# A change to a kernel

A Trainium2 kernel in raw Bass. Each change is traced through the code before it is run; then its result is given, and at the end why.

## The inputs

From the reference program:

~~~python
kernel_name = 'mk_prb_d1_jaxref_r4_d99979'
_drawn_inputs = setup_inputs
def setup_inputs(seed: int=0):
    np.random.seed(seed)
    _w = jnp.asarray
    def _L0_attn_setup():
        import math
        import jax, jax.numpy as jnp
        import numpy as np
        N_EMBD = 256
        N_HEAD = 16
        HEAD_DIM = N_EMBD // N_HEAD
        def alibi_slopes(n_heads):
            start = 2.0 ** (-2.0 ** (-(math.log2(n_heads) - 3)))
            return np.array([start * start ** i for i in range(n_heads)], dtype=np.float32)
        key = jax.random.key(seed)
        k1, k2, k3 = jax.random.split(key, 3)
        B, T, C = (2, 512, N_EMBD)
        x = jax.random.normal(k1, (B, T, C), dtype=jnp.float32)
        w_attn = jax.random.normal(k2, (3 * C, C), dtype=jnp.float32) * (1.0 / math.sqrt(C))
        w_proj = jax.random.normal(k3, (C, C), dtype=jnp.float32) * (1.0 / math.sqrt(C))
        return {'x': x, 'w_attn': w_attn, 'w_proj': w_proj}
    _L0_attn_in = _L0_attn_setup()
    def _L0_ffn_setup():
        import jax, jax.numpy as jnp
        import numpy as np
        K = 2
        CAP_FACTOR = 1.25
        key = jax.random.key(seed)
        ks = jax.random.split(key, 6)
        B, T, C, H, E = (8, 512, 256, 1024, 8)
        return {'x': jax.random.normal(ks[0], (B, T, C), dtype=jnp.float32), 'Wr': jax.random.normal(ks[1], (C, E), dtype=jnp.float32) * 0.02, 'W1': jax.random.normal(ks[2], (E, C, H), dtype=jnp.float32) * 0.02, 'b1': jax.random.normal(ks[3], (E, H), dtype=jnp.float32) * 0.02, 'W2': jax.random.normal(ks[4], (E, H, C), dtype=jnp.float32) * 0.02, 'b2': jax.random.normal(ks[5], (E, C), dtype=jnp.float32) * 0.02}
    _L0_ffn_in = _L0_ffn_setup()
    _d = {'L0_attn_x': _L0_attn_in['x'], 'L0_attn_w_attn': _L0_attn_in['w_attn'], 'L0_attn_w_proj': _L0_attn_in['w_proj'], 'L0_ffn_Wr': _L0_ffn_in['Wr'], 'L0_ffn_W1': _L0_ffn_in['W1'], 'L0_ffn_b1': _L0_ffn_in['b1'], 'L0_ffn_W2': _L0_ffn_in['W2'], 'L0_ffn_b2': _L0_ffn_in['b2']}
    _x0 = _d['L0_attn_x']
    _d['L0_attn_x'] = jax.random.normal(jax.random.fold_in(jax.random.key(seed), 1), (32, 512, 256), dtype=_x0.dtype)
    del _x0
    return _d
def setup_inputs(seed=0):
    import zlib
    import numpy as np
    out = dict(_drawn_inputs(seed))
    spreads = {}
    factors = {'L0_ffn_b1': 34.903, 'L0_ffn_b2': 8.0}
    for name, (base, spread) in spreads.items():
        noise = np.random.default_rng([zlib.crc32(name.encode()), seed]).standard_normal(out[name].shape)
        drawn = base * np.exp(spread * noise) if base else spread * noise
        out[name] = jnp.asarray(drawn.astype(out[name].dtype))
    for name, factor in factors.items():
        out[name] = (out[name] * factor).astype(out[name].dtype)
    return out
~~~

## The kernel

This version passes the check below. Parts that the changes do not touch are left out, as marked.

~~~python
from contextlib import ExitStack
import concourse.bass as bass
from concourse import mybir
F32 = mybir.dt.float32
F16 = mybir.dt.float16
BF16 = mybir.dt.bfloat16
U32 = mybir.dt.uint32
U16 = mybir.dt.uint16
I32 = mybir.dt.int32
ALU = mybir.AluOpType
ACT = mybir.ActivationFunctionType
AX = mybir.AxisListType
RMAX = bass.bass_isa.ReduceOp.max
P = 128
T, C = 512, 256
NT = T // P
NC = C // P
NH, HD = 16, 16
E, HF = 8, 1024
# ... lines 20 to 29 left out
HPG = 4
NG = NH // HPG
HALF = NH // 2
LEAD = 6
P_OFF = {0: 0, 1: 512, 3: 896, 2: 1024}
P_LEN = 1280
SCORE_UNITS = ((0,), (1, 3), (2,))
NU = len(SCORE_UNITS)
ROW_ALIBI, ROW_MAX = 64, 96
# ... lines 39 to 43 left out
def first_batch(b):
    return isinstance(b, int) and b == 0
def apart(eng):
    eng.nop(nofuse=True)
class Count:
    def __init__(self, before):
        self.before, self.n = before, 0
# ... lines 51 to 53 left out
def attention_phase(nc, top, x, waT, wpT, wr, c_mask, c_kbias, c_ident, c_ident32, c_maskT, xhl_dram, acc_dram,
                    qk_dram, logits, scales):
    NB = x.shape[0]
    x_v = x.rearrange("b (j p) c -> b p j c", p=P)
    with ExitStack() as ctx:
        def sb(name, shape, dt):
            return ctx.enter_context(nc.sbuf_tensor(name, shape, dt))
        def ps(name, shape, dt):
            return ctx.enter_context(nc.psum_tensor(name, shape, dt))
        def sem(name):
            return top.enter_context(nc.semaphore(name))
        def sc(n, lo=0, hi=P):
            return scales[lo:hi, n:n + 1]
        wa32 = sb("wa32", [P, NC, 3 * C], F32)
        wp32 = sb("wp32", [P, NC, C], F32)
        wr32 = sb("wr32", [P, NC, E], F32)
        wa = sb("wa", [P, 2, NC, 3 * C], F16)
        wp = sb("wp", [P, 2, NC, C], F16)
        wrs = sb("wrs", [P, NC, 2, E], F16)
        mask_q = sb("mask_q", [P, T], F32)
        ident = sb("ident", [P, P], F16)
        ident32 = sb("ident32", [P, P], F32)
        identb = sb("identb", [P, P], BF16)
        mask_k = sb("mask_k", [P, P], BF16)
        xin = sb("xin", [P, NT, C], F32)
        stats = sb("stats", [P, NT, 6], F32)
        mv = sb("mv", [P, NT, 2], F32)
        rstd = sb("rstd", [P, 4, NT], F32)
        xs = sb("xs", [P, NT, C], F32)
        xhl = sb("xhl", [P, NT, 2, C], F16)
        xT = sb("xT", [P, 2, NC, T], F16)
# ... lines 85 to 90 stand in the diff
        c_rows = sb("c_rows", [2 * HPG * NT, 2, P], F16)
        probs = sb("probs", [P, 2, HPG, P_LEN], F32)
        y_sums = sb("y_sums", [P, T], F32)
        y_rec = sb("y_rec", [P, NT, HPG], F32)
        y_nrm = sb("y_nrm", [P, NT, C], F32)
        y_hl = sb("y_hl", [P, 2, NT, C], F16)
        yT = sb("yT", [P, 2, NC, T], F16)
        x_res = sb("x_res", [P, NT, C], F32)
        acc = sb("acc", [P, NT, C], F32)
        ps_max = ps("ps_max", [P, 2, T], F32)
        ps_st = ps("ps_st", [P, 2, T], F32)
        ps_y = ps("ps_y", [P, T], F32)
        ps_c = ps("ps_c", [P, T], F32)
        ps_m = ps("ps_m", [P, 2, T], F32)
# ... lines 105 to 109 left out
        s_fill = sem("s_fill")
        s_kb = sem("s_kb")
        with nc.Block() as block:
            @block.sync
            def _(sp):
# ... lines 115 to 120 left out
                sp.wait_ge(s_fill, 3)
# ... lines 122 to 125 left out
            def _(dve):
# ... lines 127 to 149 left out
                dve.tensor_scalar(sc(A_INV), sc(A_POW), X_SCALE, None, ALU.mult).then_inc(s_sc, 1)
# ... lines 151 to 158 left out
                dve.tensor_scalar(sc(KS), sc(SQ), sc(A_INV), None, ALU.mult).then_inc(s_sc, 1)
                dve.wait_ge(s_sc, own.next())
                dve.tensor_scalar(sc(QS), sc(KS), HD ** -0.5, None, ALU.mult).then_inc(s_sc, 1)
# ... lines 162 to 169 left out
                dve.wait_ge(s_fill, 3)
                rows = slice(ROW_ALIBI, ROW_ALIBI + 3)
# ... lines 172 to 174 left out
            def _(pool):
                pool.memset(q_st[:], 0.0).then_inc(s_fill, 1)
                pool.memset(k_st[:], 0.0).then_inc(s_fill, 1)
                pool.wait_ge(s_fill, 2)
                pool.memset(k_st[ROW_MAX:ROW_MAX + 2], ROW_UP).then_inc(s_fill, 1)
                pool.wait_ge(s_fill, 3)
                pool.memset(v_ones[:], 1.0).then_inc(s_fill, 1)
# ... lines 182 to 184 left out
            def _(act):
                act.wait_ge(s_sc, 17)
                act.activation(wa[:, 0], wa32[:], ACT.Copy, scale=sc(A_POW)).then_inc(s_whi, 1)
                act.activation(wp[:, 0], wp32[:], ACT.Copy, scale=sc(P_POW)).then_inc(s_whi, 1)
                for c in range(NC):
                    act.activation(wrs[:, c, 0, :], wr32[:, c, :], ACT.Copy, scale=sc(R_POW)).then_inc(s_whi, 1)
# ... lines 191 to 193 left out
        guess_made = sem("guess_made")
        root_made = sem("root_made")
        xhl_split = sem("xhl_split")
        xhl_stored = sem("xhl_stored")
        t_ready = sem("t_ready")
        xt_hi = sem("xt_hi")
        xt_lo = sem("xt_lo")
        r_ready = sem("r_ready")
        r_kept = sem("r_kept")
        qk_ready = sem("qk_ready")
        qk_hi = sem("qk_hi")
# ... lines 205 to 210 stand in the diff
        m_done = sem("m_done")
        c_split = sem("c_split")
        c_turned = sem("c_turned")
        c_kept = sem("c_kept")
        c_in = [sem(f"c_in{g}") for g in range(NG)]
        st_ready = sem("st_ready")
        exp_done = sem("exp_done")
        pv_ready = sem("pv_ready")
        y_kept = sem("y_kept")
        y_turned = sem("y_turned")
        y_rec_made = sem("y_rec_made")
        y_normed = sem("y_normed")
        y_split = sem("y_split")
        yt_ready = sem("yt_ready")
        yt_hi = sem("yt_hi")
        yt_lo = sem("yt_lo")
        xr_landed = sem("xr_landed")
        p_ready = sem("p_ready")
        p_kept = sem("p_kept")
        acc_stored = sem("acc_stored")
        UNITS = NH * NT
        STU = NH * NU
# ... lines 233 to 243 left out
        with nc.Block() as block:
            @block.sync
            def _(sp):
# ... lines 247 to 250 left out
                def store_xhl(b):
                    sp.wait_ge(xhl_split, 2 * b + 2)
                    sp.dma_start(xhl_dram[b], xhl[:]).then_inc(xhl_stored, 16)
                def store_q(b, h):
                    sp.wait_ge(qk_lo, 4 * b + 2 * h + 1)
# ... lines 256 to 258 left out
                def store_k(b, h):
                    sp.wait_ge(qk_lo, 4 * b + 2 * h + 2)
# ... lines 261 to 263 left out
                def stack_qk(b, g):
                    if not first_batch(b):
                        sp.wait_ge(st_ready, STU * (b - 1) + (g + 1) * HPG * NU)
# ... lines 267 to 269 left out
                    for qk, stack in ((0, q_st), (1, k_st)):
                        rows = qk_dram[b, g // 2, qk].rearrange("n (d h) t -> (n d) h t", h=HALF)
                        sp.dma_start(stack[0:3 * HD, g * HPG:(g + 1) * HPG, :], rows[:, heads, :]
                                     ).then_inc(qk_stacked[g], 16)
                def rows_c(b, g):
                    sp.wait_ge(c_kept, 4 * b + g + 1)
                    for part in range(2):
                        n = HPG * NT
                        sp.dma_start(q_st[ROW_MAX + part:ROW_MAX + part + 1, g * HPG:(g + 1) * HPG, :]
                                     .rearrange("o h (t q) -> o (h t) q", q=P),
                                     c_rows[part * n:(part + 1) * n, g % 2, :]).then_inc(c_in[g], 16)
                def load_res(b):
                    if not first_batch(b):
                        sp.wait_ge(p_kept, 2 * b)
                    sp.dma_start(x_res[:], x_v[b]).then_inc(xr_landed, 16)
                def store_acc(b):
                    for n in range(2):
                        sp.wait_ge(p_kept, 2 * b + n + 1)
# ... lines 288 to 325 left out
                sp.wait_ge(xhl_stored, 16 * NB)
                sp.wait_ge(acc_stored, 32 * NB)
            @block.gpsimd
            def _(pool):
                def root(b):
# ... lines 331 to 333 left out
                    for step in range(4):
# ... lines 335 to 339 left out
                        apart(pool)
# ... lines 341 to 345 left out
                def split_x(b):
                    pool.wait_ge(xs_made, b + 1)
                    if not first_batch(b):
                        pool.wait_ge(t_ready, 2 * b)
                        pool.wait_ge(xhl_stored, 16 * b)
                    apart(pool)
                    pool.tensor_copy(xhl[:, :, 0, :], xs[:]).then_inc(xhl_split, 1)
                    pool.wait_ge(xhl_split, 2 * b + 1)
                    pool.tensor_tensor(xhl[:, :, 1, :], xs[:], xhl[:, :, 0, :], ALU.subtract).then_inc(xhl_split, 1)
                def split_y(b):
                    if not first_batch(b):
                        pool.wait_ge(yt_ready, 2 * b)
                    pool.wait_ge(y_normed, 4 * b + 4)
                    apart(pool)
# ... lines 360 to 366 stand in the diff
                        root(i + 2)
                        split_x(i + 2)
                for b in range(2):
                    root(b)
                    split_x(b)
                run_turns(pool, turn)
                split_y(NB - 1)
            @block.vector
            def _(dve):
                LN_STEPS = 2 * NT + 2
                def statistics(b):
                    dve.wait_ge(x_landed, 16 * (b + 1))
                    for j in range(NT):
                        dve.bn_stats(stats[:, j, :], xin[:, j, :]).then_inc(ln_own, 1)
                def guess(b):
                    own = Count(LN_STEPS * b + NT)
                    dve.wait_ge(ln_own, own.before)
                    apart(dve)
# ... lines 385 to 398 left out
                def scale_x(b):
                    dve.wait_ge(root_made, ROOT_STEPS * (b + 1))
                    if not first_batch(b):
                        dve.wait_ge(xhl_split, 2 * b)
# ... lines 403 to 406 left out
                def keep_xt(b):
                    dve.wait_ge(t_ready, 2 * b + 2)
                    dve.tensor_copy(xT[:, 1], ps_m[:, 1, :].bitcast(F16).rearrange("p (c t) -> p c t", c=NC)
                                    ).then_inc(xt_lo, 1)
                def keep_logits(b):
                    dve.wait_ge(r_ready, b + 1)
                    dve.tensor_reduce(logits[:, b], ps_m[:, 0, 0:NT * 2 * E].rearrange("p (j l e) -> p j e l", j=NT, l=2),
                                      AX.X, ALU.add).then_inc(r_kept, 1)
                def low_qk(b, n):
                    h, qk = n // 2, n % 2
                    dve.wait_ge(qk_hi, 4 * b + n + 1)
                    dve.scalar_tensor_tensor(qk_rows[:, h, qk, 1, :], ps_m[:, 1 - qk, :], sc(KS if qk else QS),
                                             qk_rows[:, h, qk, 0, :], ALU.mult, ALU.subtract).then_inc(qk_lo, 1)
                def maximum(b, h, qt):
                    g, j = h // HPG, h % HPG
                    dve.wait_ge(m_ready, UNITS * b + h * NT + qt + 1)
# ... lines 423 to 428 left out
                def negate(b, g):
                    dve.wait_ge(m_done, UNITS * b + (g + 1) * HPG * NT)
# ... lines 431 to 437 left out
                def normalise(b, g):
                    if g == 0 and not first_batch(b):
                        dve.wait_ge(y_split, 2 * b)
                    dve.wait_ge(y_turned, 4 * b + g + 1)
                    rows = ps_y[:].rearrange("p (t j s d) -> p t j s d", t=NT, j=HPG, s=2)
                    dve.reciprocal(y_rec[:], rows[:, :, :, 1, 0]).then_inc(y_rec_made, 1)
                    dve.wait_ge(y_rec_made, 4 * b + g + 1)
                    dve.scalar_tensor_tensor(
                        y_nrm[:, :, g * HPG * HD:(g + 1) * HPG * HD].rearrange("p t (j d) -> p t j d", j=HPG),
                        rows[:, :, :, 0, :], sc(Y_SC),
                        y_rec[:].rearrange("p t (j o) -> p t j o", o=1).to_broadcast([P, NT, HPG, HD]),
                        ALU.mult, ALU.mult).then_inc(y_normed, 1)
                def keep_yt(b):
                    dve.wait_ge(yt_ready, 2 * b + 2)
                    dve.tensor_copy(yT[:, 1], ps_m[:, 1, :].bitcast(F16).rearrange("p (c t) -> p c t", c=NC)
                                    ).then_inc(yt_lo, 1)
                def add_input(b, n):
                    if n == 0:
                        dve.wait_ge(xr_landed, 16 * (b + 1))
                        if not first_batch(b):
                            dve.wait_ge(acc_stored, 32 * b)
                    dve.wait_ge(p_ready, 2 * b + n + 1)
                    dve.scalar_tensor_tensor(acc[:, 2 * n:2 * n + 2], ps_m[:, 1 - n, :].rearrange("p (j c) -> p j c", c=C),
# ... lines 461 to 488 stand in the diff
                        head = ahead(i, h, front)
                        for qt in range(NT):
                            if qt == 2:
                                between(i, h, first, norm, front)
                            if head:
                                maximum(*head, qt)
                        if head and head[1] % HPG == HPG - 1:
                            negate(head[0], head[1] // HPG)
                statistics(0)
                guess(0)
                scale_x(0)
                statistics(1)
                guess(1)
                keep_xt(0)
                scale_x(1)
                keep_logits(0)
                for n in range(4):
                    low_qk(0, n)
# ... lines 507 to 514 left out
                add_input(NB - 1, 0)
                add_input(NB - 1, 1)
            @block.scalar
            def _(act):
                def keep_xt(b):
                    act.wait_ge(t_ready, 2 * b + 1)
                    act.activation(xT[:, 0], ps_m[:, 0, :].bitcast(F16).rearrange("p (c t) -> p c t", c=NC), ACT.Copy
                                   ).then_inc(xt_hi, 1)
                def keep_yt(b):
                    act.wait_ge(yt_ready, 2 * b + 1)
                    act.activation(yT[:, 0], ps_m[:, 0, :].bitcast(F16).rearrange("p (c t) -> p c t", c=NC), ACT.Copy
                                   ).then_inc(yt_hi, 1)
                def high_qk(b, n):
                    h, qk = n // 2, n % 2
                    act.wait_ge(qk_ready, 4 * b + n + 1)
                    if not first_batch(b):
                        act.wait_ge(qk_stored[h], 64 * b)
                    act.activation(qk_rows[:, h, qk, 0, :], ps_m[:, 1 - qk, :], ACT.Copy, scale=sc(KS if qk else QS)
                                   ).then_inc(qk_hi, 1)
# ... lines 534 to 543 stand in the diff
                        act.wait_ge(c_in[g - 2], 32 * (b + 1))
                    elif not first_batch(b):
                        act.wait_ge(c_in[g + 2], 32 * b)
                    act.activation(c_rows[:, g % 2, :], ps_c[0:2 * HPG * NT, 0:P // 2].bitcast(F16), ACT.Copy
                                   ).then_inc(c_kept, 1)
                def exps(b, h):
                    g, j = h // HPG, h % HPG
                    if j == 0 and (g >= 2 or not first_batch(b)):
                        act.wait_ge(pv_ready, 4 * b + g - 1)
                    for u in range(NU):
                        n = h * NU + u
                        act.wait_ge(st_ready, STU * b + n + 1)
                        size = min(T, P_LEN - u * T)
                        act.activation(probs[:, g % 2, j, u * T:u * T + size], ps_st[:, n % 2, 0:size], ACT.Exp,
                                       scale=sc(S_INV)).then_inc(exp_done, 1)
                def keep_y(b, g):
                    act.wait_ge(pv_ready, 4 * b + g + 1)
                    if g or not first_batch(b):
                        act.wait_ge(y_turned, 4 * b + g)
                    act.activation(y_sums[:], ps_y[:], ACT.Copy).then_inc(y_kept, 1)
                def turn(i, first=False, norm=True, front=True):
                    for h in range(NH):
                        head = ahead(i, h - 1, front)
# ... lines 567 to 654 stand in the diff
                        pe.wait_ge(qk_stacked[h // HPG], 32 * (b + 1))
                    if u >= 2 or not first_batch(b):
                        pe.wait_ge(m_done, UNITS * b + u - 1)
                    n = (qt + 1) * P
                    pe.matmul(ps_max[:, qt % 2, 0:n], q_st[0:K_MAXIMA, h, qt * P:n], k_st[0:K_MAXIMA, h, 0:n],
                              start=True, stop=True).then_inc(m_ready, 1)
                def turn_c(b, g):
                    pe.wait_ge(c_split, 2 * (4 * b + g) + 2)
                    if g >= 1 or not first_batch(b):
                        pe.wait_ge(c_kept, 4 * b + g)
                    pe.transpose(ps_c[0:2 * HPG * NT, 0:P // 2].bitcast(F16),
                                 c_hl[:, g % 2].rearrange("p l n -> p (l n)"), ident[:]).then_inc(c_turned, 1)
                def scores(b, h, u):
                    n = h * NU + u
                    if n % (HPG * NU) == 0:
                        pe.wait_ge(c_in[h // HPG], 32 * (b + 1))
                    if n >= 2 or not first_batch(b):
                        pe.wait_ge(exp_done, STU * b + n - 1)
                    for kt in SCORE_UNITS[u]:
                        at, size = P_OFF[kt] - u * T, T - kt * P
                        pe.matmul(ps_st[:, n % 2, at:at + size], k_st[0:K_SCORES, h, kt * P:(kt + 1) * P],
                                  q_st[0:K_SCORES, h, kt * P:T], start=True, stop=False, skip_group_check=True)
# ... lines 677 to 699 stand in the diff
                        for qt in range(NT):
                            if head:
                                score_maxima(*head, qt)
                            if qt == 0 and head_before and head_before[1] % HPG == HPG - 1:
# ... lines 704 to 751 stand in the diff
    N = NB * NT
    with ExitStack() as ctx:
        def sb(name, shape, dt):
            return ctx.enter_context(nc.sbuf_tensor(name, shape, dt))
        def sem(name):
            return top.enter_context(nc.semaphore(name))
        def sc(n):
            return scales[:, n:n + 1]
        stage = w2s[:].rearrange("p l k e n -> p (l k e n)").bitcast(F32).rearrange("p (e n) -> p e n", e=E)
        RING = 4
        ring = sb("ring", [P, RING, NC * HF], F32)
# ... lines 763 to 766 left out
        brow = sb("brow", [P, NB], F32)
# ... lines 768 to 773 left out
        before = sb("before", [P, NB, NT, E], BF16)
# ... lines 775 to 789 left out
        with nc.Block() as block:
# ... lines 791 to 819 left out
            def _(act):
                act.wait_ge(s_route, 1)
                act.activation(t1[:], t0[:], ACT.Exp, scale=sc(R_INV)).then_inc(s_exp, 1)
                act.wait_ge(s_pow, 1)
                for e in range(E):
                    act.activation(w1s[:, 0, :, e, :], stage[:, e].rearrange("p (c h) -> p c h", c=NC), ACT.Copy,
                                   scale=sc(W1_POW)).then_inc(s_hi, 1)
                act.wait_ge(s_c, 6 * 16)
                act.activation(b1s[:], b1s[:], ACT.Copy, scale=sc(H_POW)).then_inc(s_b1, 1)
                act.wait_ge(s_pow, 2)
                for e in range(E):
# ... lines 831 to 833 left out
                    act.activation(w2s[:, 0, :, e, :], ring[:, e % RING].rearrange("p (k n) -> p k n", k=NM), ACT.Copy,
                                   scale=sc(W2_POW)).then_inc(s_hi, 1)
# ... lines 836 to 847 left out
            def _(dve):
# ... lines 849 to 910 left out
                dve.scalar_tensor_tensor(sc(BOUND), sc(V_1), float(C), sc(V_B), ALU.mult, ALU.add).then_inc(s_own, 1)
# ... lines 912 to 975 left out
def expert_phase(nc, top, c_iota, xhl_dram, acc_dram, y_dram, out, scales, spare, pos_slot, weight,
                 row_of, w1s, w2s, b1s, b2b):
    NB = pos_slot.shape[1]
# ... lines 979 to 983 left out
    MH = NM // 2
    with ExitStack() as ctx:
        def sb(name, shape, dt):
            return ctx.enter_context(nc.sbuf_tensor(name, shape, dt))
        def ps(name, shape, dt):
            return ctx.enter_context(nc.psum_tensor(name, shape, dt))
        def sem(name):
            return top.enter_context(nc.semaphore(name))
        def sc(n):
            return scales[:, n:n + 1]
# ... lines 994 to 1025 left out
        with nc.Block() as block:
            @block.sync
            def _(sp):
# ... lines 1029 to 1076 left out
                sp.wait_ge(out_stored, 16 * NB)
                sp.wait_ge(o_stored, NTI * E * 16 * NQ)
            @block.gpsimd
            def _(pool):
                def high_h(q, e):
                    for n in range(NM // 2):
# ... lines 1083 to 1090 left out
                        at = n % 2 * 2
                        pool.tensor_copy(hs[:, n // 2, 0, at:at + 2], relu[:, at:at + 2]).then_inc(h_hi, 1)
# ... lines 1093 to 1118 left out
            def _(act):
# ... lines 1120 to 1127 left out
                def hidden(q, e):
                    for m in range(NM):
# ... lines 1130 to 1133 left out
                        act.activation(relu[:, m % 4], ps_h[:, (NM * e + m) % H_BANKS, 0:GS], ACT.Relu,
                                       bias=b1s[:, e, m:m + 1], scale=sc(UP_SC)).then_inc(relued, 1)
# ... lines 1136 to 1147 left out
            def _(dve):
# ... lines 1149 to 1165 left out
                def low_h(q, e, half):
                    for n in range(2 * half, 2 * half + 2):
                        dve.wait_ge(h_hi, NM // 2 * (E * q + e) + n + 1)
                        at = n % 2 * 2
                        dve.tensor_tensor(hs[:, half, 1, at:at + 2], relu[:, at:at + 2], hs[:, half, 0, at:at + 2],
                                          ALU.subtract).then_inc(h_lo, 1)
                def keep_y(q, e):
                    for t, (lo, hi) in enumerate(TILES):
                        u = NTI * (E * q + e) + t
                        dve.wait_ge(o_ready, u + 1)
                        if e or not first_batch(q):
                            dve.wait_ge(o_stored, NTI * 16 * (E * q + e))
                        dve.scalar_tensor_tensor(yo[0:hi - lo, t], ps_o[0:hi - lo, t, 0:C],
                                                 scales[0:hi - lo, DOWN_SC:DOWN_SC + 1], b2b[0:hi - lo, e],
                                                 ALU.mult, ALU.add).then_inc(o_kept, 1)
# ... lines 1181 to 1227 left out
            def _(pe):
                def dispatch(q, bb):
# ... lines 1230 to 1232 left out
                    for c in range(NC):
                        for part in range(2):
                            for half in range(2):
                                if c or part or bb or not first_batch(q):
                                    if part:
                                        pe.wait_ge(xb_hi, 4 * n + 2 * c + half + 1)
                                    else:
                                        pe.wait_ge(xb_lo, 4 * n + 2 * c + half - 1)
# ... lines 1241 to 1246 left out
                def up(q, e, half):
# ... lines 1248 to 1250 left out
                    for m in range(half * MH, (half + 1) * MH):
# ... lines 1252 to 1254 left out
                        terms = [(l, r, c) for c in range(NC) for l, r in ((0, 0), (1, 0), (0, 1))]
# ... lines 1256 to 1260 left out
                def down(q, e, half):
                    pe.wait_ge(h_lo, NM // 2 * (E * q + e) + 2 * (half + 1))
                    for t, (lo, hi) in enumerate(TILES):
# ... lines 1264 to 1266 left out
                        terms = [(l, r, k) for k in range(MH) for l, r in ((0, 0), (0, 1), (1, 0))]
# ... lines 1268 to 1287 left out
def program(nc, x, waT, wpT, wr, w1, b1T, w2, b2, c_mask, c_kbias, c_ident, c_ident32, c_maskT, c_tri, c_erank, c_erow, c_brow,
            c_iota, out):
    NB = x.shape[0]
    xhl_dram = nc.dram_tensor("xhl_scratch", [NB, P, NT, 2, C], F16, kind="Internal").ap()
    acc_dram = nc.dram_tensor("acc_scratch", [NB, P, NT, C], F32, kind="Internal").ap()
    qk_dram = nc.dram_tensor("qk_scratch", [NB, 2, 2, 3, P, T], F16, kind="Internal").ap()
# ... lines 1294 to 1313 left out
def constants(nb):
# ... lines 1315 to 1320 left out
    for _ in range(3):
        part = rest.astype(np.float16)
# ... lines 1323 to 1341 left out
def qkv_columns(w):
    import numpy as np
    qk = w[:2 * C].reshape(2, 2, HALF, HD, C).transpose(0, 1, 3, 2, 4).reshape(2 * C, C)
# ... lines 1345 to 1368 left out
~~~

## The check

Each version is built for the chip and then run in the instruction-level simulator with its race detector on. The run must end, and the outputs must be finite and agree with the reference within bounds. A version can fail by a data race, a semaphore race, a deadlock, NaN or inf, wrong values, a read of memory that it has not written, or a refusal by the build. The simulator fills memory that was never written with NaN and refuses most reads of bytes that still belong to an earlier tile. The race detector takes semaphore waits and drains, with what follows from them, as order. Queue order serves between TensorE's matmuls and transposes, except in the row-tile case below; on another engine it does not order a compute instruction's write after an earlier compute instruction's read, whatever the distance. It also counts as data races, when nothing orders them, two engines on one PSUM bank and 32-partition quadrant, reads included; two matmuls from different row tiles of one tiling mode into one bank and quadrant; and two Pool instructions in which different Q7 cores both read or both write the same 16 partitions, the cores being counted from each operand's start partition. A wait on an engine's compute instruction covers its earlier compute instructions. Most reads of SBUF or PSUM bytes last written under another tensor's name are refused, padding included.

## Change 1, to the kernel above

~~~diff
--- before.py
+++ after.py
@@ -85,6 +85,7 @@
         qk_rows = sb("qk_rows", [P, 2, 2, 2, T], F16)
         q_st = sb("q_st", [P, NH, T], F16)
         k_st = sb("k_st", [P, NH, T], F16)
+        v_next = sb("v_next", [P, NT, C], F32)
         v_ones = sb("v_ones", [P, NT, NH, 2 * HD], F32)
         maxima = sb("maxima", [P, 2, HPG * NT], F32)
         c_hl = sb("c_hl", [P, 2, 2, HPG * NT], F16)
@@ -205,6 +206,7 @@
         qk_lo = sem("qk_lo")
         v_ready = sem("v_ready")
         v_kept = sem("v_kept")
+        v_placed = sem("v_placed")
         qk_stored = [sem(f"qk_stored{h}") for h in range(2)]
         qk_stacked = [sem(f"qk_stacked{g}") for g in range(NG)]
         m_ready = sem("m_ready")
@@ -360,7 +362,15 @@
                     pool.tensor_copy(y_hl[:, 0], y_nrm[:]).then_inc(y_split, 1)
                     pool.wait_ge(y_split, 2 * b + 1)
                     pool.tensor_tensor(y_hl[:, 1], y_nrm[:], y_hl[:, 0], ALU.subtract).then_inc(y_split, 1)
+                def place_v(b):
+                    pool.wait_ge(v_kept, 2 * b + 2)
+                    if not first_batch(b):
+                        pool.wait_ge(pv_ready, 4 * b)
+                    apart(pool)
+                    pool.tensor_copy(v_ones[:, :, :, 0:HD], v_next[:].rearrange("p j (h d) -> p j h d", d=HD)
+                                     ).then_inc(v_placed, 1)
                 def turn(i, first=False, norm=True, front=True):
+                    place_v(i)
                     if not first:
                         split_y(i - 1)
                     if norm:
@@ -461,28 +471,28 @@
                                              sc(ACC_SC), x_res[:, 2 * n:2 * n + 2], ALU.mult, ALU.add
                                              ).then_inc(p_kept, 1)
                 def between(i, h, first, norm, front):
+                    if front:
+                        if h == 1:
+                            keep_xt(i + 1)
+                        if h == 3:
+                            keep_logits(i + 1)
+                        if h in (4, 5, 7, 8):
+                            low_qk(i + 1, (4, 5, 7, 8).index(h))
                     if not first:
-                        if h == 2:
+                        if h == 3:
                             normalise(i - 1, 3)
-                        if h == 8:
+                        if h == 11:
                             keep_yt(i - 1)
-                        if h in (10, 11):
-                            add_input(i - 1, h - 10)
-                    if front:
-                        if h == 3:
-                            keep_xt(i + 1)
-                        if h == 4:
-                            keep_logits(i + 1)
-                        if h in (4, 5, 6, 7):
-                            low_qk(i + 1, h - 4)
-                    if h in (6, 10, 14):
-                        normalise(i, (h - 6) // 4)
+                        if h in (12, 13):
+                            add_input(i - 1, h - 12)
+                    if h in (7, 11, 15):
+                        normalise(i, h // 4 - 1)
                     if norm:
+                        if h == 6:
+                            statistics(i + 2)
                         if h == 9:
-                            statistics(i + 2)
-                        if h == 11:
                             guess(i + 2)
-                        if h == 13:
+                        if h == 10:
                             scale_x(i + 2)
                 def turn(i, first=False, norm=True, front=True):
                     for h in range(NH):
@@ -534,10 +544,9 @@
                 def keep_v(b, n):
                     act.wait_ge(v_ready, 2 * b + n + 1)
                     if not first_batch(b):
-                        act.wait_ge(pv_ready, 4 * b)
-                    act.activation(v_ones[:, 2 * n:2 * n + 2, :, 0:HD].rearrange("p j h d -> p (j h) d"),
-                                   ps_m[:, 1 - n, :].rearrange("p (jh d) -> p jh d", d=HD), ACT.Copy, scale=sc(A_INV)
-                                   ).then_inc(v_kept, 1)
+                        act.wait_ge(v_placed, b)
+                    act.activation(v_next[:, 2 * n:2 * n + 2], ps_m[:, 1 - n, :].rearrange("p (j c) -> p j c", c=C),
+                                   ACT.Copy, scale=sc(A_INV)).then_inc(v_kept, 1)
                 def keep_c(b, g):
                     act.wait_ge(c_turned, 4 * b + g + 1)
                     if g >= 2:
@@ -567,88 +576,108 @@
                         if head and head[1] % HPG == HPG - 1:
                             keep_c(head[0], head[1] // HPG)
                         exps(i, h)
-                        if h == 0 and not first:
+                        if front:
+                            if h == 0:
+                                keep_xt(i + 1)
+                            if h in (3, 4, 6, 7):
+                                high_qk(i + 1, (3, 4, 6, 7).index(h))
+                            if h in (14, 15):
+                                keep_v(i + 1, h - 14)
+                        if h == 1 and not first:
                             keep_y(i - 1, 3)
-                        if h in (0, 1):
-                            keep_v(i, h)
-                        if front:
-                            if h == 2:
-                                keep_xt(i + 1)
-                            if h in (3, 4, 5, 6):
-                                if h == 4:
-                                    keep_y(i, 0)
-                                high_qk(i + 1, h - 3)
-                        elif h == 4:
-                            keep_y(i, 0)
-                        if h == 7 and not first:
+                        if h in (5, 9, 13):
+                            keep_y(i, h // 4 - 1)
+                        if h == 10 and not first:
                             keep_yt(i - 1)
-                        if h in (8, 12):
-                            keep_y(i, h // 4 - 1)
-                act.wait_ge(s_fill, 4)
                 keep_xt(0)
                 for n in range(4):
                     high_qk(0, n)
+                for n in range(2):
+                    keep_v(0, n)
                 keep_c(0, 0)
                 run_turns(act, turn)
                 keep_y(NB - 1, 3)
                 keep_yt(NB - 1)
             @block.tensor
             def _(pe):
-                def products(out, left, right):
+                def products(out, left, right, start, end):
                     terms = [(l, r, c) for c in range(NC) for l, r in ((0, 0), (1, 0), (0, 1))]
-                    for n, (l, r, c) in enumerate(terms):
+                    for n in range(start, end):
+                        l, r, c = terms[n]
                         last = pe.matmul(out, left(l, c), right(r, c), start=(n == 0), stop=(n == len(terms) - 1),
                                          skip_group_check=True)
                     return last
-                def transpose_rows(rows, part):
+                def row_products(bank, left, right, quarter):
+                    j, half = quarter // 2, quarter % 2
+                    return products(bank[:, j * C:(j + 1) * C], lambda l, c: left(l, c, j), right, 3 * half, 3 * half + 3)
+                def transpose_rows(rows, quarter):
+                    part, c = quarter // 2, quarter % 2
                     bank = ps_m[:, part, :].bitcast(F16).rearrange("p (c t) -> p c t", c=NC)
-                    for c in range(NC):
-                        for j in range(NT):
-                            last = pe.transpose(bank[:, c, j * P:(j + 1) * P], rows[:, j, c * P:(c + 1) * P], ident[:])
+                    for j in range(NT):
+                        last = pe.transpose(bank[:, c, j * P:(j + 1) * P], rows(part)[:, j, c * P:(c + 1) * P], ident[:])
                     return last
-                def transpose_x(b):
-                    if not first_batch(b):
+                def transpose_x(b, quarter):
+                    if quarter == 0 and not first_batch(b):
                         pe.wait_ge(v_kept, 2 * b)
-                    for part in range(2):
-                        pe.wait_ge(xhl_split, 2 * b + part + 1)
-                        transpose_rows(xhl[:, :, part], part).then_inc(t_ready, 1)
-                def router(b):
-                    pe.wait_ge(xt_hi, b + 1)
-                    pe.wait_ge(xt_lo, b + 1)
-                    for j in range(NT):
-                        for n in range(2 * NC):
-                            part, c = n // NC, n % NC
-                            last = pe.matmul(ps_m[:, 0, j * 2 * E:(j + 1) * 2 * E], xT[:, part, c, j * P:(j + 1) * P],
-                                             wrs[:, c].rearrange("p l e -> p (l e)"), start=(n == 0),
-                                             stop=(n == 2 * NC - 1), skip_group_check=True)
-                    last.then_inc(r_ready, 1)
-                def qk(b, n):
+                    if quarter % 2 == 0:
+                        pe.wait_ge(xhl_split, 2 * b + quarter // 2 + 1)
+                    last = transpose_rows(lambda part: xhl[:, :, part], quarter)
+                    if quarter % 2 == 1:
+                        last.then_inc(t_ready, 1)
+                def router(b, quarter):
+                    if quarter == 0:
+                        pe.wait_ge(xt_hi, b + 1)
+                        pe.wait_ge(xt_lo, b + 1)
+                    j = quarter
+                    for n in range(2 * NC):
+                        part, c = n // NC, n % NC
+                        last = pe.matmul(ps_m[:, 0, j * 2 * E:(j + 1) * 2 * E], xT[:, part, c, j * P:(j + 1) * P],
+                                         wrs[:, c].rearrange("p l e -> p (l e)"), start=(n == 0),
+                                         stop=(n == 2 * NC - 1), skip_group_check=True)
+                    if quarter == 3:
+                        last.then_inc(r_ready, 1)
+                def qk(b, n, quarter):
                     h, is_k = n // 2, n % 2
-                    if n >= 2:
+                    if quarter == 0 and n >= 2:
                         pe.wait_ge(qk_lo, 4 * b + n - 1)
-                    elif n == 1:
+                    if quarter == 0 and n == 1:
                         pe.wait_ge(r_kept, b + 1)
                     at = is_k * C + h * P
-                    products(ps_m[:, 1 - is_k, :], lambda l, c: wa[:, l, c, at:at + P], lambda r, c: xT[:, r, c, :]
-                             ).then_inc(qk_ready, 1)
-                def values(b, n):
-                    for j in (2 * n, 2 * n + 1):
-                        last = products(ps_m[:, 1 - n, (j % 2) * C:(j % 2 + 1) * C],
-                                        lambda l, c: xT[:, l, c, j * P:(j + 1) * P],
-                                        lambda r, c: wa[:, r, c, 2 * C:3 * C])
-                    last.then_inc(v_ready, 1)
-                def transpose_y(b, banks_free):
-                    pe.wait_ge(*banks_free)
-                    for part in range(2):
-                        pe.wait_ge(y_split, 2 * b + part + 1)
-                        transpose_rows(y_hl[:, part], part).then_inc(yt_ready, 1)
-                def project(b, n):
-                    pe.wait_ge(yt_hi, b + 1)
-                    pe.wait_ge(yt_lo, b + 1)
-                    for j in (2 * n, 2 * n + 1):
-                        last = products(ps_m[:, 1 - n, (j % 2) * C:(j % 2 + 1) * C],
-                                        lambda l, c: yT[:, l, c, j * P:(j + 1) * P], lambda r, c: wp[:, r, c, :])
-                    last.then_inc(p_ready, 1)
+                    last = products(ps_m[:, 1 - is_k, :], lambda l, c: wa[:, l, c, at:at + P], lambda r, c: xT[:, r, c, :],
+                                    (0, 2, 3, 5)[quarter], (2, 3, 5, 6)[quarter])
+                    if quarter == 3:
+                        last.then_inc(qk_ready, 1)
+                def values(b, n, quarter, first=False):
+                    if quarter == 0:
+                        if first:
+                            pe.wait_ge(qk_lo, 4 * b + 4)
+                        else:
+                            pe.wait_ge(p_kept, 2 * (b - 2) + n + 1)
+                    last = row_products(ps_m[:, 1 - n], lambda l, c, j: xT[:, l, c, (2 * n + j) * P:(2 * n + j + 1) * P],
+                                        lambda r, c: wa[:, r, c, 2 * C:3 * C], quarter)
+                    if quarter == 3:
+                        last.then_inc(v_ready, 1)
+                def transpose_y(b, front, quarter):
+                    if quarter == 0:
+                        if front:
+                            pe.wait_ge(qk_lo, 4 * (b + 2) + 4)
+                        elif b == NB - 1:
+                            pe.wait_ge(p_kept, 2 * b)
+                        else:
+                            pe.wait_ge(v_kept, 2 * (b + 2))
+                    if quarter % 2 == 0:
+                        pe.wait_ge(y_split, 2 * b + quarter // 2 + 1)
+                    last = transpose_rows(lambda part: y_hl[:, part], quarter)
+                    if quarter % 2 == 1:
+                        last.then_inc(yt_ready, 1)
+                def project(b, n, quarter):
+                    if quarter == 0:
+                        pe.wait_ge(yt_hi, b + 1)
+                        pe.wait_ge(yt_lo, b + 1)
+                    last = row_products(ps_m[:, 1 - n], lambda l, c, j: yT[:, l, c, (2 * n + j) * P:(2 * n + j + 1) * P],
+                                        lambda r, c: wp[:, r, c, :], quarter)
+                    if quarter == 3:
+                        last.then_inc(p_ready, 1)
                 def score_maxima(b, h, qt):
                     u = h * NT + qt
                     if u % (HPG * NT) == 0:
@@ -677,23 +706,50 @@
                         last = pe.matmul(ps_st[:, n % 2, at:at + P], identb[:], mask_k[:], start=False, stop=True,
                                          skip_group_check=True)
                     last.then_inc(st_ready, 1)
-                def weighted_sums(b, g):
-                    pe.wait_ge(exp_done, STU * b + (g + 1) * HPG * NU)
-                    if g == 0:
-                        pe.wait_ge(v_kept, 2 * (b + 1))
-                    if g >= 1 or not first_batch(b):
-                        pe.wait_ge(y_normed, 4 * b + g)
-                    for kt in range(NT):
-                        for j in range(HPG):
-                            last = pe.matmul(ps_y[32 * j:32 * j + 32, kt * P:T], v_ones[:, kt, g * HPG + j, :],
-                                             probs[:, g % 2, j, P_OFF[kt]:P_OFF[kt] + T - kt * P],
-                                             start=(kt == 0), stop=(kt == NT - 1), skip_group_check=True)
-                    last.then_inc(pv_ready, 1)
-                def turn_y(b, g):
-                    pe.wait_ge(y_kept, 4 * b + g + 1)
-                    for j in range(NT):
-                        last = pe.transpose(ps_y[:, j * P:(j + 1) * P], y_sums[:, j * P:(j + 1) * P], ident32[:])
-                    last.then_inc(y_turned, 1)
+                def weighted_sums(b, g, quarter):
+                    if quarter == 0:
+                        pe.wait_ge(exp_done, STU * b + (g + 1) * HPG * NU)
+                        if g == 0:
+                            pe.wait_ge(v_placed, b + 1)
+                        if g >= 1 or not first_batch(b):
+                            pe.wait_ge(y_normed, 4 * b + g)
+                    kt = quarter
+                    for j in range(HPG):
+                        last = pe.matmul(ps_y[32 * j:32 * j + 32, kt * P:T], v_ones[:, kt, g * HPG + j, :],
+                                         probs[:, g % 2, j, P_OFF[kt]:P_OFF[kt] + T - kt * P],
+                                         start=(kt == 0), stop=(kt == NT - 1), skip_group_check=True)
+                    if quarter == 3:
+                        last.then_inc(pv_ready, 1)
+                def turn_y(b, g, quarter):
+                    if quarter == 0:
+                        pe.wait_ge(y_kept, 4 * b + g + 1)
+                    j = quarter
+                    last = pe.transpose(ps_y[:, j * P:(j + 1) * P], y_sums[:, j * P:(j + 1) * P], ident32[:])
+                    if quarter == 3:
+                        last.then_inc(y_turned, 1)
+                def between(i, h, quarter, first, front):
+                    if front:
+                        if h == 0:
+                            transpose_x(i + 1, quarter)
+                        if h == 2:
+                            router(i + 1, quarter)
+                        if h in (3, 4, 6, 7):
+                            qk(i + 1, (3, 4, 6, 7).index(h), quarter)
+                        if h in (14, 15):
+                            values(i + 1, h - 14, quarter, first)
+                    if not first:
+                        if h == 1:
+                            weighted_sums(i - 1, 3, quarter)
+                        if h == 2:
+                            turn_y(i - 1, 3, quarter)
+                        if h == 10:
+                            transpose_y(i - 1, front, quarter)
+                        if h in (11, 12):
+                            project(i - 1, h - 11, quarter)
+                    if h in (5, 9, 13):
+                        weighted_sums(i, h // 4 - 1, quarter)
+                    if h in (6, 10, 14):
+                        turn_y(i, h // 4 - 1, quarter)
                 def turn(i, first=False, norm=True, front=True):
                     for h in range(NH):
                         head, head_before = ahead(i, h, front), ahead(i, h - 1, front)
@@ -704,48 +760,32 @@
                                 turn_c(head_before[0], head_before[1] // HPG)
                             if qt < NU:
                                 scores(i, h, qt)
-                        if h == 0 and not first:
-                            weighted_sums(i - 1, 3)
-                        if h == 1 and not first:
-                            turn_y(i - 1, 3)
-                        if h in (0, 1):
-                            values(i, h)
-                        if h in (4, 8, 12):
-                            weighted_sums(i, h // 4 - 1)
-                        if h in (5, 9, 13):
-                            turn_y(i, h // 4 - 1)
-                        if front:
-                            if h == 2:
-                                transpose_x(i + 1)
-                            if h == 3:
-                                router(i + 1)
-                            if h in (3, 4, 5, 6):
-                                qk(i + 1, h - 3)
-                        if not first:
-                            if h == 7:
-                                transpose_y(i - 1, (qk_lo, 4 * (i + 1) + 4) if front else (v_kept, 2 * (i + 1)))
-                            if h in (9, 10):
-                                project(i - 1, h - 9)
-                    if first:
-                        pe.wait_ge(qk_lo, 8)
-                    else:
-                        pe.wait_ge(p_kept, 2 * i)
-                transpose_x(0)
-                router(0)
+                            between(i, h, qt, first, front)
+                for quarter in range(4):
+                    transpose_x(0, quarter)
+                for quarter in range(4):
+                    router(0, quarter)
                 for n in range(4):
-                    qk(0, n)
+                    for quarter in range(4):
+                        qk(0, n, quarter)
+                for n in range(2):
+                    for quarter in range(4):
+                        values(0, n, quarter, first=True)
                 for h in range(LEAD):
                     for qt in range(NT):
                         score_maxima(0, h, qt)
                     if h == HPG:
                         turn_c(0, 0)
-                pe.wait_ge(qk_lo, 4)
                 run_turns(pe, turn)
-                weighted_sums(NB - 1, 3)
-                turn_y(NB - 1, 3)
-                transpose_y(NB - 1, (p_kept, 2 * NB - 2))
-                project(NB - 1, 0)
-                project(NB - 1, 1)
+                for quarter in range(4):
+                    weighted_sums(NB - 1, 3, quarter)
+                for quarter in range(4):
+                    turn_y(NB - 1, 3, quarter)
+                for quarter in range(4):
+                    transpose_y(NB - 1, False, quarter)
+                for n in range(2):
+                    for quarter in range(4):
+                        project(NB - 1, n, quarter)
 def routing_phase(nc, top, w1, b1T, w2, b2, c_tri, c_erank, c_erow, c_brow, logits, scales, pos_slot, weight, row_of,
                   w1s, w2s, b1s, b2b):
     NB = logits.shape[1]
~~~

### Trace

1. The hunks in order.
 - SBUF: `v_next` [P, NT, C] F32 is added, 4*256*4 = 4096 bytes per partition.
 - Semaphores: `v_placed` is added.
 - Pool: `place_v(b)` copies `v_next` into `v_ones[..., 0:HD]`, first thing in each turn.
 - Vector `between`: new heads for `keep_xt` (1), `keep_logits` (3), `low_qk` (4, 5, 7, 8), `normalise`, `keep_yt` (11), `add_input` (12, 13), `statistics`, `guess`, `scale_x`.
 - Scalar `keep_v`: writes `v_next`, waits on `v_placed`.
 - Scalar turn: new heads, `keep_v(i + 1, ...)` at 14 and 15, `act.wait_ge(s_fill, 4)` removed.
 - Tensor: the `ps_m` and `ps_y` helpers are cut into quarters; a new `between(i, h, qt, first, front)` runs inside the `qt` loop, touching `ps_m`, `ps_y` and their semaphores. Prologue and tail are unrolled in quarters; the end-of-turn waits go.

2. `v_next` and `v_ones`. `keep_v(b, n)` writes `v_next[:, 2n:2n+2]`, 512 fp32 per partition, from `ps_m[:, 1 - n]`, also 512. `place_v(b)` waits `v_kept >= 2b + 2`, so both halves are written. Reuse: `keep_v(b)` waits `v_placed >= b`, which is `place_v(b-1)`. `weighted_sums(b, 0)` waits `v_placed >= b + 1`, and `place_v(b)` waits `pv_ready >= 4b`, the last reader of batch b-1. No gap.

3. Does removing `act.wait_ge(s_fill, 4)` leave the ones memset unordered? The memset is on Pool, and so is the new writer. Pool runs `split_x(0)` before turn 0, and `pool.wait_ge(xhl_split, 2 * b + 1)` waits on a later Pool instruction, which covers the memset. Tensor reads only after `v_placed`. Pool touches SBUF only. Closed.

4. The `ps_m` banks in turn i run: `transpose_x` h0 (banks 0, 1), `router` h2 (bank 0), `qk` h3, 4, 6, 7 (banks 1, 0, 1, 0), `transpose_y` h10, `project` h11, 12 (banks 1, 0), `values` h14, 15 (banks 1, 0).
 - `transpose_x(i+1)` waits `v_kept >= 2(i+1)`, the reads of `values(i)`.
 - `router` waits `xt_hi` and `xt_lo`.
 - `qk` n=1 waits `r_kept`; n=2 and 3 wait `qk_lo >= 4b + n - 1`, the same bank's previous reader.
 - `transpose_y(i-1)` waits `qk_lo >= 4(i+1) + 4`. For i=31 the wait is `v_kept >= 64`, which is `values(31)`. The tail uses `p_kept >= 62`.
 - `values(i+1, n)` waits `p_kept >= 2(i-1) + n + 1`; with `first`, `qk_lo >= 8`.
 Bank reuse is ordered.

5. Do the quarters break accumulation? `products` slices (0,2), (2,3), (3,5), (5,6) cover 0..5 with start only at n=0. `row_products` finishes column block 0 in quarters 0 and 1, block 1 in 2 and 3. A later start clears has_written bits, not data, as the Trainium skill's PSUM page says, and block 0 is finished by then. `weighted_sums` quarters are kt 0..3, and no other `ps_y` matmul falls in those heads. Accumulation holds.

6. `xT` is overwritten by `keep_xt(i+1)` after `t_ready`. `values(i)` precedes those transposes on the tensor queue, where matmuls complete in program order. Closed.

7. Progress: each tensor wait now sits inside a head's `qt` loop, so the vector position that satisfies it matters. The vector loop is `for qt in range(NT): if qt == 2: between(...)`, then `if head: maximum(*head, qt)`. Thus vector `between` at head h comes after the maxima of qt 0 and 1 at that head. A tensor wait in quarter 0 of head h precedes `score_maxima(*head, 1)`, so what it needs must come from vector head h-1 or earlier.
 - `router` h2 needs `keep_xt` h1: fine.
 - `qk` n=1 at h4 needs `keep_logits` h3; n=2 at h6 needs low 0 at h4; n=3 at h7 needs low 1 at h5: fine.
 - `transpose_y` h10 needs low 3 at h8: fine.
 - `weighted_sums` at h9 and h13 needs `normalise` at h7 and h11: fine.
 - `values` h14, h15 needs `add_input` h12, h13: fine.
 - `project(i-1, 0)` at h11 has `pe.wait_ge(yt_lo, b + 1)` in quarter 0. Its only producer is vector `keep_yt(i - 1)`, under `if h == 11`. Same head.

8. Run this for i=1, the first turn with `first` false, at h=11, with `front` true.
 - `ahead` is left out. Both engines call the same `ahead(i, h, front)`, and the prologue primes heads 0..LEAD-1 = 0..5, so h=11 yields head 17, which is (2, 1).
 - Tensor, qt=0: `score_maxima(2, 1, 0)` brings `m_ready` to 64*2 + 4 + 1 = 133, then `scores(1, 11, 0)`, then `between(1, 11, 0, ...)`, which calls `project(0, 0, 0)` and waits `yt_lo >= 1`.
 - Vector: `maximum(2, 1, 0)` waits `m_ready >= 133` and passes. `maximum(2, 1, 1)` waits `m_ready >= 134`. Only after it comes `between`, holding `keep_yt(0)`, whose `then_inc(yt_lo, 1)` is the first increment.
 - The increment to 134 is in `score_maxima(2, 1, 1)`, which follows the blocked `project` on the tensor queue.

9. Can anything else break that cycle? `yt_lo` is printed with one producer, `keep_yt` on Vector; the tail call cannot precede turn 1. Both queues issue in program order, and semaphore waits block the issuing engine. The call `between(i, h, qt, first, front)` is inside the qt loop beside `if qt < NU`, so `project` quarter 0 is not deferred to the end of the head. The old `project` ran after its loop, with `keep_yt` at a lower head. The cycle stands.

10. Remaining places. Scalar `keep_yt` at h10 follows `exps(i, 10)`, and `transpose_y` runs in tensor h10, so `yt_hi` arrives. `keep_y(i, 0)` at h5 waits `pv_ready` from tensor h5, whose scores need exps issued before it. Pool's `place_v(i)` waits for `pv_ready >= 4i` from tensor h1, which needs no later Pool work. The order of the sync turn is left out, so its fit with the moved heads is not judged.

11. The data ordering and counts examined hold. The fault is a circular wait in turn 1, head 11: Tensor waits for `yt_lo` 1, Vector waits for `m_ready` 134, each behind the other. It depends on no timing, and no earlier race was found. The forecast is a deadlock.

Verdict before the run: it deadlocks (chance of passing: 4 in 100).

### Result

The version deadlocked.

~~~text
DeadlockException: Deadlock detected!
simulate(): machine quiescent with 12 timeline(s) still parked — deadlock:
  Core 0: PE waits for DVE, DVE waits for PE.
  The program has branches, so an instruction said to be still to come may never run.
  Core 0: PE is stuck at I-4026 (Matmult, kernel.py:607): yt_lo (Sem150) is 0 and must be >= 1. DVE I-1522 (TensorCopy, kernel.py:462) would add 1, but comes 4 instructions after I-1515, where DVE is stuck; 3 more instructions would add to it.
  Core 0: DVE is stuck at I-1515 (EventSemaphore, just before kernel.py:435): m_ready (Sem131) is 133 and must be >= 134. PE I-3427 (Matmult, kernel.py:688) adds 1 on each pass of its loop, and PE is stuck in that loop at I-4026; 167 more instructions would add to it.
  Core 0: ACT is stuck at I-2451 (Activation, kernel.py:566): st_ready (Sem140) is 82 and must be >= 83. PE I-3439 (Matmult, kernel.py:706) adds 1 on each pass of its loop, and PE is stuck in that loop at I-4026; 143 more instructions would add to it.
  Core 0: PL is stuck at I-624 (RegisterAlu, just before kernel.py:370): v_kept (Sem123) is 4 and must be >= 6. ACT
~~~

## Trying a fix

Step 8 found this: `project(0, 0, 0)` holds PE on `yt_lo` 0, needing 1, while DVE at `m_ready` 133 needs 134 before `keep_yt(0)`. The repair must put Vector's `keep_yt` a head before `project`; head 10 leaves later `ps_m` users in place.

~~~diff
--- before.py
+++ after.py
@@ -482,5 +482,5 @@
                         if h == 3:
                             normalise(i - 1, 3)
-                        if h == 11:
+                        if h == 10:
                             keep_yt(i - 1)
                         if h in (12, 13):
~~~

At head 10 Vector waits for `transpose_y` quarter 3. Tensor can get there: `score_maxima` of `qt` 3 needs `m_done` only through `qt` 1, which Vector has issued before `between`. Then `yt_lo` rises before head 11. Bank order, counts and space stay unchanged. The main risk is the left-out sync order in turn 1, where the later `add_input` heads could block `store_acc` ahead of a needed load. Chance of passing: 83 in 100.

The patched version passed the check.

The run confirms that this one line removes the deadlock and that the left-out sync order tolerates it; the patched version was not run on a chip. It cures the fault. "The repair must put Vector's `keep_yt` a head before `project`" is too strong: issuing `project` later could also break the cycle. Given up is slack: in head 10 Vector's last two maxima now queue behind `transpose_y` quarter 3. The printed code shows no other place to mend.

## Why change 1 failed

The deciding rule is the in-order issue of each engine: a wait holds everything behind it on that engine, so two engines that each wait for an increment behind the other's wait cannot proceed. The printed queues of Tensor and Vector show it. Before the change, `project` ran after its `qt` loop at head 9, with the vector `keep_yt` already at head 8. A chip would hang too; the Trainium skill's page on debugging hangs lists unsatisfiable semaphore waits as a cause.

The trace in hindsight. Step 7 decided it, by placing the vector `between` after the maxima of `qt` 0 and 1. Steps 8 and 9 hold as well. The result supports the reading of `ahead`, whose body is left out: the stuck count agrees with head 17 being (2, 1). Step 10 rightly left the sync order open, since the deadlock does not depend on it; the patched version passed with that order as it stands. Whether it has an unrelated fault is answered only as far as the simulator pass goes.

To carry over. When whole stages are cut up and issued inside another engine's handshake loop, check for every new wait, in whichever slice it stands, that its producer on the other engine is not queued behind a handshake that the waiting engine signals only after that wait. A producer at the same step is safe if every handshake in front of it is signalled before the wait.
